# A change to a kernel

A Trainium2 kernel in raw Bass. Each change is traced through the code before it is run; then its result is given, and at the end why.

## The inputs

From the reference program:

~~~python
kernel_name = 'mk_adaln_attn_ffn_d1_seqx_r4_b85a25'
~~~

The reference program's inputs, by name, type and shape:

~~~text
x: float32 [64, 64, 512]
itok_B_1_198: int32 [64]
itok_B_0_6: int32 [64]
L0_cond_weights: float32 [200, 64, 64]
L0_attn_Wq: float32 [512, 512]
L0_attn_bq: float32 [512]
L0_attn_Wk: float32 [512, 256]
L0_attn_bk: float32 [256]
L0_attn_Wv: float32 [512, 256]
L0_attn_bv: float32 [256]
L0_attn_Wo: float32 [512, 512]
L0_attn_bo: float32 [512]
L0_attn_Wr: float32 [512, 16]
L0_attn_br: float32 [16]
L0_cond2_W: float32 [512, 512]
L0_cond2_A: float32 [8, 16, 512]
L0_cond2_Bm: float32 [8, 512, 16]
L0_cond2_scalings: float32 [8]
L0_ffn_gate_W_packed: int32 [4096, 256]
L0_ffn_gate_scales: float32 [4096, 16]
L0_ffn_up_W_packed: int32 [4096, 256]
L0_ffn_up_scales: float32 [4096, 16]
L0_ffn_down_W_packed: int32 [512, 2048]
L0_ffn_down_scales: float32 [512, 128]
~~~

## The kernel

This version passes the check below. Parts that the changes do not touch are left out, as marked.

~~~python
from contextlib import ExitStack
import numpy as np
import concourse.bass as bass
from concourse import mybir
F32 = mybir.dt.float32
F32R = mybir.dt.float32r
I32 = mybir.dt.int32
U32 = mybir.dt.uint32
BF16 = mybir.dt.bfloat16
ALU = mybir.AluOpType
ACT = mybir.ActivationFunctionType
AX_X = mybir.AxisListType.X
P = 128
HEADS, KV_HEADS, HD = 16, 8, 32
ROPE_THETA = 1000000.0
RANK, ADAPTERS = 16, 8
TOK = 256
# ... lines 18 to 24 left out
HI, LO = 0, 1
def split_product(passes):
    return [(HI, HI), (HI, LO), (LO, HI)]
THREE = split_product(3)
def build(nc, a, out):
    B, C, D = a["x"].shape
    NCP = a["gate_packed"].shape[0]
    KC = D // P
    NB = TOK // C
    NP = NB // 2
    NT = B // NB
# ... lines 36 to 51 left out
    with ExitStack() as ctx:
        def sem(name):
            return ctx.enter_context(nc.semaphore(name))
# ... lines 55 to 58 left out
        sb = sb_in(ctx)
# ... lines 60 to 66 left out
        with ExitStack() as token_stage:
            sb = sb_in(token_stage)
            ps = ps_in(token_stage)
            wq = sb("wq", [P, 2, KC, 512], F32R)
            wk = sb("wk", [P, 2, KC, 256], F32R)
            wv = sb("wv", [P, 2, KC, 256], F32R)
            wo = sb("wo", [P, 2, KC, 512], F32R)
# ... lines 74 to 82 left out
            cos = sb("cos", [P, C], F32)
            sin = sb("sin", [P, C], F32)
            identity = sb("identity", [P, P], F32)
# ... lines 86 to 96 left out
            x1 = sb("x1", [P, NP, D], F32)
# ... lines 98 to 100 left out
            rank = sb("rank", [NB * HEADS, C], F32)
            top8 = sb("top8", [NB * HEADS, 8], F32)
            key_bias = sb("key_bias", [NB * HEADS, C], BF16)
            bias_rows = sb("bias_rows", [2 * NB, KV_HEADS * C], BF16)
            rope_in = sb("rope_in", [P, 2, TOK], F32)
            rope_sin = sb("rope_sin", [P, 2, TOK], F32)
            qT = sb("qT", [P, 2, NB, 2, C], F32)
            kT = sb("kT", [P, 2, TOK], F32)
            v_sb = sb("v_sb", [P, 2, NP, KV_HEADS, HD], F32)
            with ExitStack() as staging:
# ... lines 111 to 121 stand in the diff
            h_out = sb("h_out", [P, 2, 2, TOK], F32R)
# ... lines 123 to 129 stand in the diff
            ps = ps_in(ffn_stage)
            w_slot = [sb(f"w_slot{k}", [P, 3, 2, 2, 512], F32R) for k in range(GB)]
            h_in = [sb(f"h_in{k}", [P, KC, 2, TILE], F32R) for k in range(2)]
# ... lines 133 to 151 left out
        x_ld = [sem("x_ld0"), sem("x_ld1")]
        proj_full = [sem("proj_full0"), sem("proj_full1")]
        proj_free = [sem("proj_free0"), sem("proj_free1")]
# ... lines 155 to 165 stand in the diff
        h_hi = sem("h_hi")
        h_stored = [sem("h_stored0"), sem("h_stored1")]
        packed_ld = [sem(f"packed_ld{m}") for m in range(3)]
        dq_step, w_used, w_step = sem("dq_step"), sem("w_used"), sem("w_step")
# ... lines 170 to 175 stand in the diff
        acc_ld = [sem("acc_ld0"), sem("acc_ld1")]
        acc_stored = [sem("acc_stored0"), sem("acc_stored1")]
        gate_full = [sem("gate_full0"), sem("gate_full1")]
        up_full = [sem("up_full0"), sem("up_full1")]
        down_done, down_full, acc_added = sem("down_done"), sem("down_full"), sem("acc_added")
        sq_done, gin_done, tanh_done, gval_done = sem("sq_done"), sem("gin_done"), sem("tanh_done"), sem("gval_done")
# ... lines 182 to 192 stand in the diff
            bank = BANK[name]
            def count(names):
# ... lines 195 to 206 stand in the diff
        def evacuated(eng, it, name):
            eng.wait_ge(proj_free[BANK[name]], uses_before(it, name) + 1 + PRIMED)
        RAW = [("wr", wr, HEADS), ("wk", wk, 256), ("wq", wq, 512), ("wv", wv, 256),
               ("wo", wo, 512), ("w2", w2, 512), ("wa", wa, P), ("wb", wb, None)]
# ... lines 211 to 221 left out
        def _(sp):
            for q in (*h_stored, x1_stored):
                sp.sem_inc(q, PRIMED)
            def passed():
                sp.sem_inc(sp_passed, 1)
            sp.dma_start(cond_of[0:C, :], a["cond_index"][0:1, :].to_broadcast([C, B // 2])).then_inc(index_ld, 16)
            sp.dma_start(cond_of[C:P, :], a["cond_index"][1:2, :].to_broadcast([C, B // 2])).then_inc(index_ld, 16)
            sp.dma_start(columns[:], a["columns"]).then_inc(index_ld, 16)
            sp.dma_start(x_in[:, 0], x_v[0]).then_inc(x_ld[0], 16)
# ... lines 231 to 247 left out
            def route(it, t):
                evacuated(sp, it, "z")
                passed()
                sp.dma_start(z_scr[t].rearrange("b h c -> h b c"), z_sb[:].rearrange("h (b c) -> h b c", c=C)).then_inc(z_stored, 16)
                sp.wait_ge(z_stored, (t + 1) * 16)
                passed()
                sp.dma_start(z_rows[:], z_scr[t].rearrange("b h c -> (b h) c")).then_inc(z_ld, 16)
# ... lines 255 to 261 left out
            def tail(it, f, half):
                for n in range(KC):
                    evacuated(sp, it, f"h{n}")
                    passed()
                    sp.dma_start(h_scr[f, :, n, :, half * TOK:(half + 1) * TOK], h_out[:, n % 2].bitcast(F32)).then_inc(h_stored[n % 2], 16)
            def iteration(it, f, par, more_x=True):
                t = it
                if more_x:
# ... lines 270 to 279 stand in the diff
                evacuated(sp, it, "o1")
                passed()
                sp.dma_start(x1_v[t], x1[:]).then_inc(x1_stored, 16)
            route(AHEAD, 0)
# ... lines 284 to 331 left out
            def pair_body(g, p, first=False, last_of_group=False, very_last=False):
                pair = g * NPAIR + p
                i0 = pair * 2
                s0 = p * 2
# ... lines 336 to 386 left out
        def _(pool):
            pool.sem_inc(w_step, PRIMED)
            def passed():
                pool.sem_inc(pool_passed, 1)
# ... lines 391 to 400 left out
            for q in range(B // 2):
                pool.indirect_dma_start(mix[:, q, :], None, cond_rows, bass.IndirectOffsetOnAxis(ap=cond_row[:, q:q + 1], axis=0)) \
                    .then_inc(gather_first if q < NP else gather_rest, 16)
            for m in range(3):
                load_packed(0, m)
            def weight_block(c, k, last):
# ... lines 407 to 409 left out
                pool.tensor_tensor(lut_v[:, par, :], lut_v[:, par, :], signed_scale[:, par, :].bitcast(F32), ALU.mult).then_inc(w_used, 1)
# ... lines 411 to 416 left out
                passed()
                pool.tensor_copy(w_parts[:, par, HI, :], lut_v[:, par, :]).then_inc(w_step, 1)
                pool.wait_ge(w_step, c * 12 + 2 * k + 1 + PRIMED)
                pool.tensor_tensor(w_parts[:, par, LO, :], lut_v[:, par, :], w_parts[:, par, HI, :].bitcast(F32), ALU.subtract).then_inc(w_step, 1)
                pool.wait_ge(w_step, c * 12 + 2 * k + 2 + PRIMED)
                passed()
                pool.dma_start(w_scr[c, :, m, nib], w_parts[:, par].bitcast(F32)).then_inc(w_stored[par], 16)
                if k == 5:
# ... lines 425 to 457 stand in the diff
            for k in range(6):
                weight_block(NCP - 1, k, True)
            for q in w_stored:
# ... lines 461 to 466 stand in the diff
            def products(out_ap, pairs, start=True, stop=True):
# ... lines 468 to 477 stand in the diff
                                        mix_tile[:, par, q].rearrange("p b c -> p (b c)"), start=True, stop=True)
                    ins.then_inc(done, 1)
            def routing(it):
                bank, done = ready(it, "z")
                evacuated(pe, it, "hs2")
                evacuated(pe, it, "hs3")
                products(bank[0:HEADS, 0:TOK], [(wr[:, i, c, :], hs[:, j, c, :]) for c in range(KC) for i, j in THREE]).then_inc(done, 1)
            def project(it, name, w):
                bank, done = ready(it, name)
                n = int(name[1])
                products(bank[:, 0:TOK], [(w[:, i, c, n * P:(n + 1) * P], hs[:, j, c, :]) for c in range(KC) for i, j in THREE]).then_inc(done, 1)
            def value(it, q):
                bank, done = ready(it, f"v{q}")
                products(bank[:, 0:256], [(hs[:, i, c, q * P:(q + 1) * P], wv[:, j, c, :]) for c in range(KC) for i, j in THREE]).then_inc(done, 1)
            def score(t, q):
                pe.wait_ge(scores_used, t * NP + q + PRIMED)
# ... lines 494 to 496 left out
                for i in range(4):
                    for b in range(2):
                        if i > 0:
                            pe.wait_ge(score_step, (t * NP + q) * 8 + 2 * (i - 1) + b + 1)
                        cols = slice(q * P + b * C, q * P + (b + 1) * C)
                        for gc in range(2):
                            ins = pe.matmul(scores[:, b, 4 * gc + i, :], qT[32 * i:32 * i + 32, gc, 2 * q + b].rearrange("p r c -> p (r c)"),
                                            kT[32 * i:32 * i + 32, gc, cols], start=False, stop=True,
# ... lines 505 to 511 stand in the diff
                ins.then_inc(pT_full, 1)
            def attend(t, par, q):
                pe.wait_ge(pT_used, t * NP + q + 1 + PRIMED)
                pe.wait_ge(pv_used, t * NP + q + PRIMED)
# ... lines 516 to 549 stand in the diff
                products(bank[:, 0:TOK], [(w2[:, i, c, n * P:(n + 1) * P], x1T[:, j, c, :]) for c in range(KC) for i, j in THREE], stop=False)
# ... lines 551 to 607 stand in the diff
            for name in ("k0", "k1"):
                project(AHEAD, name, wk)
            pe.wait_ge(raw_lo, SPLIT["wq"])
            for name in ("q0", "q1", "q2", "q3"):
                project(AHEAD, name, wq)
            pe.wait_ge(raw_lo, SPLIT["wv"])
            value(AHEAD, 0)
            value(AHEAD, 1)
            iteration(0, 0, 0, do_tail=False)
            pe.wait_ge(raw_lo, len(RAW))
            with pe.Fori(0, NT // 2 - 1) as n:
# ... lines 619 to 626 stand in the diff
                    pe.wait_ge(h_ld[par], (pair + 1) * 16)
                if j % 2 == 0:
# ... lines 629 to 631 left out
                for m, bank, done in ((0, gate, gate_full), (1, up, up_full)):
                    pairs = [(w_slot[k][:, m, nib, u, c * 256 + nib_n * P:c * 256 + (nib_n + 1) * P], h_in[par][:, 2 * c + nib, v, :])
                             for c in range(2) for nib in range(2) for u, v in THREE]
                    products(bank[j % 2][:], pairs).then_inc(done[j % 2], 1)
            def down_step(i, j, first=False):
                k, nib_n = j // 2, j % 2
                pe.wait_ge(inter_ready, i * NS + j + 1)
                for tc in range(NQ):
                    if j == 0 and not first:
                        pe.wait_ge(acc_added, (i - 1) * NQ + tc + 1)
                    for m, (u, v) in enumerate(THREE):
                        ins = pe.matmul(down[tc][:], inter_parts[:, j % 2, u, tc * P:(tc + 1) * P], w_slot[k][:, 2, nib_n, v, :],
                                        start=(j == 0 and m == 0), stop=(j == NS - 1 and m == 2))
                    if j == NS - 1:
                        ins.then_inc(down_full, 1)
                if j < NS - 1:
                    ins.then_inc(down_done, 1)
# ... lines 649 to 669 left out
        def _(act):
            act.sem_inc(pT_used, PRIMED)
            def split(j):
                stage, hi, lo = raw_views(j)
                act.wait_ge(raw_ld[j % 2], (j // 2 + 1) * 16)
                act.activation(hi, stage, ACT.Copy).then_inc(raw_hi, 1)
            def mix_diagonal(t, par):
# ... lines 677 to 684 stand in the diff
                bank = full_wait(act, it, "z")
                act.activation(z_sb[:], bank[0:HEADS, 0:TOK], ACT.Identity, bias=br[:, 0:1]).then_inc(proj_free[BANK["z"]], 1)
            def rope_bias(it, t, c):
                name = ROPE[c]
# ... lines 689 to 695 stand in the diff
                act.activation(probs[:, q], probs[:, q], ACT.Exp, scale=ATT_SCALE).then_inc(exp_done, 1)
# ... lines 697 to 709 stand in the diff
            def hidden(it, t, n):
                bank = full_wait(act, it, f"h{n}")
                act.wait_ge(h_stored[n % 2], (t * (KC // 2) + n // 2) * 16 + PRIMED)
                act.activation(h_out[:, n % 2, HI, :], bank[:, 0:TOK], ACT.Copy).then_inc(h_hi, 1)
            def iteration(t, par, do_tail=True, do_head=True):
# ... lines 715 to 753 stand in the diff
            rope_bias(AHEAD, 0, 0)
            rope_bias(AHEAD, 0, 1)
            split(3)
            for c in range(2, 6):
                rope_bias(AHEAD, 0, c)
            for j in range(4, len(RAW)):
                split(j)
            act.wait_ge(gather_rest, (B // 2 - NP) * 16)
            iteration(0, 0, do_tail=False)
# ... lines 763 to 788 left out
        def _(dve):
            for q in (*proj_free, scores_used, pv_used, turn_used):
                dve.sem_inc(q, PRIMED)
            def passed():
                dve.sem_inc(dve_passed, 1)
            dve.wait_ge(index_ld, 48)
            dve.tensor_scalar(cond_row[:], cond_of[:], float(C), columns[:, 0:1], ALU.mult, ALU.add).then_inc(cond_row_ready, 1)
            dve.memset(mix_tile[:], 0.0).then_inc(mix_cleared, 1)
            def dequantise(c, k):
                m, nib = k // 2, k % 2
                base = c * 36 + 6 * k
                if nib == 0:
                    dve.wait_ge(packed_ld[m], (c + 1) * (48 if m < 2 else 32))
                if k >= 2:
                    dve.wait_ge(w_step, c * 12 + 2 * k - 2 + PRIMED)
                elif k == 0:
                    dve.wait_ge(w_step, c * 12 + PRIMED)
                dve.tensor_scalar(magnitude[:], packed[:, m, :], 4 * nib, 7, ALU.logical_shift_right, ALU.bitwise_and).then_inc(dq_step, 1)
                dve.tensor_scalar(signed_scale[:, k % 2, :], packed[:, m, :], 28 - 4 * nib, -2 ** 31, ALU.logical_shift_left, ALU.bitwise_and).then_inc(dq_step, 1)
                dve.wait_ge(dq_step, base + 1)
                dve.tensor_scalar(lut_line[:], magnitude[:], 2.0, -8.0, ALU.mult, ALU.add).then_inc(dq_step, 1)
                dve.wait_ge(dq_step, base + 2)
                dve.tensor_tensor(signed_scale[:, k % 2, :], signed_scale[:, k % 2, :], scales[:, m, :].bitcast(I32), ALU.bitwise_xor).then_inc(dq_step, 1)
                dve.wait_ge(dq_step, base + 3)
                dve.scalar_tensor_tensor(lut_line[:], magnitude[:], -2.0, lut_line[:], ALU.add, ALU.max).then_inc(dq_step, 1)
                dve.wait_ge(dq_step, base + 5)
                dve.scalar_tensor_tensor(lut_v[:, k % 2, :], magnitude[:], 0.5, lut_line[:], ALU.mult, ALU.max).then_inc(dq_step, 1)
            def split(j):
# ... lines 817 to 837 stand in the diff
                dve.wait_ge(z_ld, (t + 1) * 16)
                dve.tensor_scalar(rank[:], z_rows[:], SIGMOID_ONE, SIGMOID_ZERO, ALU.min, ALU.max).then_inc(topk_step, 1)
                for r in range(TOPK // 8):
                    dve.wait_ge(topk_step, s0 + 2 * r + 1)
                    passed()
                    dve.max(top8[:], rank[:]).then_inc(topk_step, 1)
                    dve.wait_ge(topk_step, s0 + 2 * r + 2)
                    passed()
                    dve.match_replace(rank[:], top8[:], rank[:], PICKED).then_inc(topk_step, 1)
                dve.wait_ge(topk_step, s0 + steps)
                dve.tensor_scalar(key_bias[:], rank[:], PICKED / 2, MASKED, ALU.is_gt, ALU.mult).then_inc(bias_ready, 1)
            def value(it, par, q):
                bank = full_wait(dve, it, f"v{q}")
                dve.tensor_tensor(v_sb[:, par, q].rearrange("p g d -> p (g d)"), bank[:, 0:256], bv[:], ALU.add).then_inc(proj_free[BANK[f"v{q}"]], 1)
            def softmax_shift(t, q):
                dve.wait_ge(score_step, (t * NP + q) * 8 + 8)
                dve.tensor_reduce(row_max[:, q], scores[:], AX_X, ALU.max).then_inc(scores_max, 1)
                dve.wait_ge(scores_max, t * NP + q + 1)
                dve.tensor_tensor(probs[:, q].rearrange("p g b c -> p b g c"), scores[:],
                                  row_max[:, q].unsqueeze(3).to_broadcast([P, 2, KV_HEADS, C]), ALU.subtract).then_inc(scores_used, 1)
            def softmax_sum(t, q):
                dve.wait_ge(exp_done, t * NP + q + 1)
                dve.tensor_reduce(row_sum[:, q], probs[:, q].rearrange("p g b c -> p b g c"), AX_X, ALU.add).then_inc(sum_step, 1)
                dve.wait_ge(sum_step, (t * NP + q) * 2 + 1)
# ... lines 862 to 876 stand in the diff
                    dve.wait_ge(residual_ready, t + 1)
                dve.tensor_tensor(x1[:, q, :], bank[:], x1[:, q, :], ALU.add).then_inc(proj_free[BANK[f"o{q}"]], 1)
            def mask_ranks(it, t):
                bank = full_wait(dve, it, "xa")
                dve.tensor_tensor(xa[:].rearrange("p (b c) -> p b c", c=C), bank[:, 0:TOK].rearrange("p (b c) -> p b c", c=C),
                                  adapter_mask[:, bass.ds(t * NB, NB)].unsqueeze(2).to_broadcast([P, NB, C]), ALU.mult).then_inc(proj_free[BANK["xa"]], 1)
            def ranks_low(t):
                dve.wait_ge(xa_hi, t + 1)
                dve.tensor_tensor(xa_parts[:, LO, :], xa[:], xa_parts[:, HI, :].bitcast(F32), ALU.subtract).then_inc(xa_lo, 1)
            def hidden(t, n):
                dve.wait_ge(h_hi, t * KC + n + 1)
                dve.tensor_tensor(h_out[:, n % 2, LO, :], proj[BANK[f"h{n}"]][:, 0:TOK], h_out[:, n % 2, HI, :].bitcast(F32), ALU.subtract) \
                   .then_inc(proj_free[BANK[f"h{n}"]], 1)
# ... lines 890 to 941 stand in the diff
            dve.wait_ge(const_ld, N_CONST * 16)
# ... lines 943 to 959 stand in the diff
                split(j)
            iteration(0, 0, 0, 0, do_tail=False)
            with dve.Fori(0, NT // 2 - 1) as n:
                iteration(n * 2 + 1, 1, n, 3)
                iteration(n * 2 + 2, 0, n + 1, 0)
            iteration(NT - 1, 1, NT // 2 - 1, 3, do_head=False)
            mask_ranks(BEHIND, NT - 1)
            ranks_low(NT - 1)
            for n in range(KC):
                hidden(NT - 1, n)
            def add_down(i, pair, par):
                dve.wait_ge(acc_ld[par], (pair + 1) * 16)
                for tc in range(NQ):
                    dve.wait_ge(down_full, i * NQ + tc + 1)
                    dve.tensor_tensor(acc[par][:, tc, :], down[tc][:], acc[par][:, tc, :], ALU.add).then_inc(acc_added, 1)
            def ffn_tile(pair, par, first=False, block_c=None):
                i = pair * 2 + par
                for j in range(NS):
# ... lines 978 to 980 left out
                    dve.scalar_tensor_tensor(gate_in[:], gate_sq[:], 1.0 / GELU_CUBIC, gate[b][:], ALU.add, ALU.mult).then_inc(gin_done, 1)
# ... lines 982 to 1002 left out
def rope_tables(C):
# ... lines 1004 to 1006 left out
    cos, sin = np.cos(emb).astype(np.float32), np.sin(emb).astype(np.float32)
    sin = np.concatenate([-sin[:, :HD // 2], sin[:, HD // 2:]], axis=-1)
    return np.ascontiguousarray(np.tile(cos.T, (4, 1))), np.ascontiguousarray(np.tile(sin.T, (4, 1)))
def kernel(**inputs):
# ... lines 1011 to 1017 left out
    B, C, D = x.shape
    MLP = get("L0_ffn_gate_W_packed").shape[0]
    NCP = MLP // 256
    NB = TOK // C
# ... lines 1022 to 1035 left out
    cos, sin = rope_tables(C)
# ... lines 1037 to 1082 left out
~~~

## The check

Each version is built for the chip and then run in the instruction-level simulator with its race detector on. The run must end, and the outputs must be finite and agree with the reference within bounds. A version can fail by a data race, a semaphore race, a deadlock, NaN or inf, wrong values, a read of memory that it has not written, or a refusal by the build. The simulator fills memory that was never written with NaN and refuses most reads of bytes that still belong to an earlier tile. The race detector takes semaphore waits and drains, with what follows from them, as order. Queue order serves between TensorE's matmuls and transposes, except in the row-tile case below; on another engine it does not order a compute instruction's write after an earlier compute instruction's read, whatever the distance. It also counts as data races, when nothing orders them, two engines on one PSUM bank and 32-partition quadrant, reads included; two matmuls from different row tiles of one tiling mode into one bank and quadrant; and two Pool instructions in which different Q7 cores both read or both write the same 16 partitions, the cores being counted from each operand's start partition. A wait on an engine's compute instruction covers its earlier compute instructions. Most reads of SBUF or PSUM bytes last written under another tensor's name are refused, padding included.

## Change 1, to the kernel above

~~~diff
--- before.py
+++ after.py
@@ -111,11 +111,10 @@
                 w_stage = sb_in(staging)("w_stage", [P, 2, KC, 512], F32)
             probs = sb("probs", [P, NP, KV_HEADS, 2, C], F32)
             probsT = sb("probsT", [P, KV_HEADS, P], F32)
-            heads_out = sb("heads_out", [P, NP, 2, KV_HEADS, HD], F32)
+            attnT = sb("attnT", [P, NP, 2, KC, P], F32R)
             row_max = sb("row_max", [P, NP, 2, KV_HEADS], F32)
             row_sum = sb("row_sum", [P, NP, 2, KV_HEADS], F32)
             row_inv = sb("row_inv", [P, NP, 2, KV_HEADS], F32)
-            attnT = sb("attnT", [P, 2, KC, P], F32R)
             x1T = sb("x1T", [P, 2, KC, TOK], F32R)
             xa = sb("xa", [P, TOK], F32)
             xa_parts = sb("xa_parts", [P, 2, TOK], F32R)
@@ -123,7 +122,7 @@
             proj = [ps(f"proj{i}", [P, 512], F32) for i in range(2)]
             scores = ps("scores", [P, 2, KV_HEADS, C], F32)
             pT = ps("pT", [P, KV_HEADS, P], F32)
-            pv = ps("pv", [P, 2, KV_HEADS, HD], F32)
+            pv = ps("pv", [P, 2, 2, 2, C], F32)
             turn = ps("turn", [P, KC, P], F32)
         with ExitStack() as ffn_stage:
             sb = sb_in(ffn_stage)
@@ -155,11 +154,11 @@
         hs_hi = sem("hs_hi")
         z_stored, z_ld = sem("z_stored"), sem("z_ld")
         topk_step, bias_ready, bias_stored, bias_ld = sem("topk_step"), sem("bias_ready"), sem("bias_stored"), sem("bias_ld")
-        rope_turned, rope_parts, rope_done = sem("rope_turned"), sem("rope_parts"), sem("rope_done")
+        rope_step, rope_done = sem("rope_step"), sem("rope_done")
         scores_max, scores_used = sem("scores_max"), sem("scores_used")
-        exp_done, sum_step = sem("exp_done"), sem("sum_step")
+        exp_done, sum_step, probs_ready = sem("exp_done"), sem("sum_step"), sem("probs_ready")
         pT_full, pT_used = sem("pT_full"), sem("pT_used")
-        pv_full, pv_used = sem("pv_full"), sem("pv_used")
+        pv_full, pv_hi, pv_used = sem("pv_full"), sem("pv_hi"), sem("pv_used")
         turn_full, turn_hi, turn_used = sem("turn_full"), sem("turn_hi"), sem("turn_used")
         residual_ready, x1_stored = sem("residual_ready"), sem("x1_stored")
         xa_hi, xa_lo = sem("xa_hi"), sem("xa_lo")
@@ -170,6 +169,7 @@
         w_stored = [sem("w_stored0"), sem("w_stored1")]
         pool_passed = sem("pool_passed")
         dve_passed = sem("dve_passed")
+        pe_passed = sem("pe_passed")
         sp_passed = sem("sp_passed")
         slot_ld = [sem(f"slot_ld{k}") for k in range(GB)]
         h_ld = [sem("h_ld0"), sem("h_ld1")]
@@ -182,11 +182,10 @@
         inter_done, inter_hi, inter_ready = sem("inter_done"), sem("inter_hi"), sem("inter_ready")
         TAIL = ["xa", "h0", "h1", "h2", "h3"]
         HEAD = ["hs0", "hs1", "hs2", "hs3", "z", "k0", "k1", "q0", "q1", "q2", "q3", "v0", "v1"]
-        USES = TAIL + ["hs0", "hs1", "hs2", "hs3", "z", "k0", "k1", "o0", "q0", "q1", "q2", "q3", "o1", "v0", "v1"]
+        USES = ["hs0", "hs1", "hs2", "hs3", "xa", "z", "h0", "h1", "h2", "h3", "k0", "k1", "q0", "q1", "o0",
+                "q2", "q3", "o1", "v0", "v1"]
         BANK = {name: n % 2 for n, name in enumerate(USES)}
-        TURNS = ["o0", "x0", "o1", "x1"]
         ROPE = ("k0", "k1", "q0", "q1", "q2", "q3")
-        NTURN = len(TURNS)
         PRIMED = 1
         FIRST, AHEAD, BEHIND = 0, "ahead", "behind"
         def uses_before(it, name):
@@ -195,12 +194,15 @@
                 return sum(BANK[x] == bank for x in names)
             if isinstance(it, str) and it == AHEAD:
                 return count(HEAD[:HEAD.index(name)])
+            before = USES[:USES.index(name)]
+            if isinstance(it, int) and it == 0:
+                return count(HEAD) + count([x for x in before if x not in TAIL])
             start = count(HEAD) - count(TAIL)
             if isinstance(it, str) and it == BEHIND:
                 return start + (NT - 1) * count(USES) + count(TAIL) + count(["o0", "o1"]) + count(TAIL[:TAIL.index(name)])
             if isinstance(it, int) and it == NT - 1:
-                return start + it * count(USES) + count([x for x in USES[:USES.index(name)] if x not in HEAD])
-            return start + it * count(USES) + count(USES[:USES.index(name)])
+                return start + it * count(USES) + count([x for x in before if x not in HEAD])
+            return start + it * count(USES) + count(before)
         def full_wait(eng, it, name):
             eng.wait_ge(proj_full[BANK[name]], uses_before(it, name) + 1)
             return proj[BANK[name]]
@@ -270,10 +272,12 @@
                     sp.wait_ge(residual_ready, t + 1)
                     passed()
                     sp.dma_start(x_in[:, par], x_v[t + 2]).then_inc(x_ld[par], 16)
+                last = isinstance(it, int) and it == NT - 1
+                if not last:
+                    route(it, t + 1)
                 if f is not None:
                     tail(it, f, 1 - par)
-                if not (isinstance(it, int) and it == NT - 1):
-                    route(it, t + 1)
+                if not last:
                     bias(t + 1)
                 evacuated(sp, it, "o0")
                 passed()
@@ -425,33 +429,23 @@
                     for q in w_stored:
                         pool.wait_ge(q, (c + 1) * 48)
                         passed()
-            def rope(t, c):
-                pool.wait_ge(rope_turned, t * 6 + c + 1)
-                for tab, buf in ((cos, rope_in), (sin, rope_sin)):
-                    v = buf[:, c % 2, :].rearrange("p (b c) -> p b c", c=C)
-                    ins = pool.tensor_tensor(v, v, tab[:].unsqueeze(1).to_broadcast([P, NB, C]), ALU.mult)
-                ins.then_inc(rope_parts, 1)
-            def iteration(t, par, c, k0, do_head=True):
+            def iteration(t, par, c, k0):
                 pool.wait_ge(x1_stored, t * 16 + PRIMED)
                 passed()
-                pool.wait_ge(turn_used, t * NTURN + PRIMED)
+                pool.wait_ge(turn_used, t * NP + PRIMED)
                 passed()
                 for q in range(NP):
                     ins = pool.tensor_tensor(x1[:, q, :], x_in[:, par, q, :], bo[:], ALU.add)
                 ins.then_inc(residual_ready, 1)
                 for n in range(3):
-                    if do_head:
-                        rope(t + 1, 2 * n)
-                        rope(t + 1, 2 * n + 1)
                     weight_block(c, k0 + n, False)
             pool.wait_ge(const_ld, N_CONST * 16)
-            for c in range(6):
-                rope(0, c)
+            pool.wait_ge(x_ld[0], 16)
             iteration(0, 0, 0, 0)
             with pool.Fori(0, NT // 2 - 1) as n:
                 iteration(n * 2 + 1, 1, n, 3)
                 iteration(n * 2 + 2, 0, n + 1, 0)
-            iteration(NT - 1, 1, NT // 2 - 1, 3, do_head=False)
+            iteration(NT - 1, 1, NT // 2 - 1, 3)
             with pool.Fori(NF, NCP - 1) as c:
                 for k in range(6):
                     weight_block(c, k, False)
@@ -461,6 +455,8 @@
                 pool.wait_ge(q, NCP * 48)
         @block.tensor
         def _(pe):
+            def passed():
+                pe.sem_inc(pe_passed, 1)
             def ready(it, name):
                 pe.wait_ge(proj_free[BANK[name]], uses_before(it, name) + PRIMED)
                 return proj[BANK[name]], proj_full[BANK[name]]
@@ -468,10 +464,10 @@
                 for n, (lhsT, rhs) in enumerate(pairs):
                     ins = pe.matmul(out_ap, lhsT, rhs, start=(start and n == 0), stop=(stop and n == len(pairs) - 1))
                 return ins
-            def mixing(it, t, tt, par):
+            def mixing(it, t, tt, par, chunks):
                 pe.wait_ge(x_ld[par], (tt + 1) * 16)
                 pe.wait_ge(mix_ready, t * 2 + 2)
-                for c in range(KC):
+                for c in chunks:
                     bank, done = ready(it, f"hs{c}")
                     for q in range(NP):
                         ins = pe.matmul(bank[:, q * P:(q + 1) * P], x_in[:, par, q, c * P:(c + 1) * P],
@@ -505,7 +501,7 @@
                                             skip_group_check=True, tile_position=(32 * i, 0))
                         ins.then_inc(score_step, 1)
             def turn_probs(t, q):
-                pe.wait_ge(exp_done, t * NP + q + 1)
+                pe.wait_ge(probs_ready, t * NP + q + 1)
                 pe.wait_ge(pT_used, t * NP + q + PRIMED)
                 for g in range(KV_HEADS):
                     ins = pe.transpose(pT[:, g, :], probs[:, q, g].rearrange("p b c -> p (b c)"), identity[:])
@@ -516,34 +512,30 @@
                 if q == 0:
                     evacuated(pe, t - 1 if not (isinstance(t, int) and t == 0) else AHEAD, "v0")
                     evacuated(pe, t - 1 if not (isinstance(t, int) and t == 0) else AHEAD, "v1")
+                passed()
                 for b in range(2):
                     if b == 1:
                         pe.wait_ge(pv_step, t * NP + q + 1)
+                        passed()
                     rows = slice(b * C, (b + 1) * C)
                     for g in range(KV_HEADS):
-                        ins = pe.matmul(pv[:, b, g, :], probsT[rows, g, :], v_sb[rows, par, q, g, :],
-                                        start=True, stop=True, tile_position=(b * C, 0))
+                        gc, i = g // 4, g % 4
+                        ins = pe.matmul(pv[32 * i:32 * i + 32, gc, :, b, :], v_sb[rows, par, q, g, :], probsT[rows, g, :],
+                                        start=True, stop=True, tile_position=(b * C, 32 * i))
                     ins.then_inc(pv_step if b == 0 else pv_full, 1)
-            def turn_heads(t, q):
-                pe.wait_ge(pv_used, t * NP + q + 1 + PRIMED)
-                pe.wait_ge(turn_used, t * NTURN + TURNS.index(f"o{q}") + PRIMED)
-                for b in range(2):
-                    for gc in range(2):
-                        ins = pe.transpose(turn[:, 2 * gc:2 * gc + 2, b * C:(b + 1) * C], heads_out[:, q, b, 4 * gc:4 * gc + 4, :].rearrange("p g d -> p (g d)"), identity[:])
-                ins.then_inc(turn_full, 1)
             def turn_rows(it, t, q):
                 evacuated(pe, it, f"o{q}")
-                pe.wait_ge(turn_used, t * NTURN + TURNS.index(f"x{q}") + PRIMED)
+                pe.wait_ge(turn_used, t * NP + q + PRIMED)
                 for c in range(KC):
                     ins = pe.transpose(turn[:, c, :], x1[:, q, c * P:(c + 1) * P], identity[:])
                 ins.then_inc(turn_full, 1)
             def out_proj(it, t, q):
                 bank, done = ready(it, f"o{q}")
-                pe.wait_ge(turn_used, t * NTURN + TURNS.index(f"o{q}") + 1 + PRIMED)
-                products(bank[:], [(attnT[:, i, c, :], wo[:, j, c, :]) for c in range(KC) for i, j in THREE]).then_inc(done, 1)
+                pe.wait_ge(pv_used, t * NP + q + 1 + PRIMED)
+                products(bank[:], [(attnT[:, q, i, c, :], wo[:, j, c, :]) for c in range(KC) for i, j in THREE]).then_inc(done, 1)
             def adapter_ranks(it, t):
                 bank, done = ready(it, "xa")
-                pe.wait_ge(turn_used, (t + 1) * NTURN + PRIMED)
+                pe.wait_ge(turn_used, (t + 1) * NP + PRIMED)
                 products(bank[:, 0:TOK], [(wa[:, i, c, :], x1T[:, j, c, :]) for c in range(KC) for i, j in THREE]).then_inc(done, 1)
             def hidden_main(it, n):
                 bank, done = ready(it, f"h{n}")
@@ -551,57 +543,58 @@
             def hidden_adapter(n):
                 products(proj[BANK[f"h{n}"]][:, 0:TOK], [(wb[:, i, n * P:(n + 1) * P], xa_parts[:, j, :]) for i, j in THREE],
                          start=False).then_inc(proj_full[BANK[f"h{n}"]], 1)
-            def tail(it, t):
-                adapter_ranks(it, t)
+            def hidden_first(it, t):
                 hidden_main(it, 0)
                 hidden_main(it, 1)
                 pe.wait_ge(xa_lo, t + 1)
                 hidden_adapter(0)
                 hidden_adapter(1)
-            def tail_rest(it):
+            def hidden_rest(it):
                 for n in (2, 3):
                     hidden_main(it, n)
                     hidden_adapter(n)
             def iteration(t, par, tt_next, do_tail=True, do_head=True):
                 it = t
                 pe.wait_ge(bias_ld, (t + 1) * 16)
-                pe.wait_ge(rope_done, (t + 1) * 6)
+                pe.wait_ge(rope_done, (t + 1) * 3)
                 score(t, 0)
-                if do_tail:
-                    tail(it, t - 1)
+                if do_head:
+                    mixing(it, t + 1, tt_next, 1 - par, (0, 1))
                 score(t, 1)
+                if do_head:
+                    mixing(it, t + 1, tt_next, 1 - par, (2, 3))
                 turn_probs(t, 0)
                 if do_tail:
-                    tail_rest(it)
-                if do_head:
-                    mixing(it, t + 1, tt_next, 1 - par)
+                    adapter_ranks(it, t - 1)
+                if do_head:
+                    routing(it)
+                if do_tail:
+                    hidden_first(it, t - 1)
                 attend(t, par, 0)
                 turn_probs(t, 1)
-                if do_head:
-                    routing(it)
+                if do_tail:
+                    hidden_rest(it)
+                if do_head:
                     project(it, "k0", wk)
-                turn_heads(t, 0)
-                if do_head:
                     project(it, "k1", wk)
                 attend(t, par, 1)
+                if do_head:
+                    project(it, "q0", wq)
+                    project(it, "q1", wq)
                 if not do_tail:
                     pe.wait_ge(raw_lo, SPLIT["wo"])
                 out_proj(it, t, 0)
                 if do_head:
-                    project(it, "q0", wq)
-                    project(it, "q1", wq)
-                turn_rows(it, t, 0)
-                turn_heads(t, 1)
-                if do_head:
                     project(it, "q2", wq)
                     project(it, "q3", wq)
+                turn_rows(it, t, 0)
                 out_proj(it, t, 1)
                 if do_head:
                     value(it, 0)
                     value(it, 1)
                 turn_rows(it, t, 1)
             pe.wait_ge(const_made, 1)
-            mixing(AHEAD, 0, 0, 0)
+            mixing(AHEAD, 0, 0, 0, range(KC))
             pe.wait_ge(raw_lo, SPLIT["wr"])
             routing(AHEAD)
             pe.wait_ge(raw_lo, SPLIT["wk"])
@@ -619,8 +612,9 @@
                 iteration(n * 2 + 1, 1, n + 1)
                 iteration(n * 2 + 2, 0, n + 1)
             iteration(NT - 1, 1, 0, do_head=False)
-            tail(BEHIND, NT - 1)
-            tail_rest(BEHIND)
+            adapter_ranks(BEHIND, NT - 1)
+            hidden_first(BEHIND, NT - 1)
+            hidden_rest(BEHIND)
             def gate_up(i, g, pair, j, par, first):
                 k, nib_n = j // 2, j % 2
                 if j == 0:
@@ -677,8 +671,8 @@
                 for b in range(2):
                     rows = slice(b * C, (b + 1) * C)
                     act.activation(mix_tile[rows, par, :, b, :], mix[rows, bass.ds(t * NP, NP), :], ACT.Copy).then_inc(mix_ready, 1)
-            def mixed(it, t):
-                for c in range(KC):
+            def mixed(it, chunks):
+                for c in chunks:
                     bank = full_wait(act, it, f"hs{c}")
                     act.activation(hs[:, HI, c, :], bank[:, 0:TOK], ACT.Copy).then_inc(hs_hi, 1)
             def logits(it):
@@ -689,7 +683,7 @@
                 bank = full_wait(act, it, name)
                 bias = bk[:, c:c + 1] if c < 2 else bq[:, c - 2:c - 1]
                 if c >= 2:
-                    act.wait_ge(rope_done, t * 6 + c - 1)
+                    act.wait_ge(rope_done, t * 3 + c // 2)
                 act.activation(rope_in[:, c % 2, :], bank[:, 0:TOK], ACT.Identity, bias=bias).then_inc(proj_free[BANK[name]], 1)
             def exp(t, q):
                 act.wait_ge(scores_used, t * NP + q + 1 + PRIMED)
@@ -697,13 +691,12 @@
             def probs_turned(t, q):
                 act.wait_ge(pT_full, t * NP + q + 1)
                 act.activation(probsT[:], pT[:], ACT.Copy).then_inc(pT_used, 1)
-            def turned(t, name, dst):
-                act.wait_ge(turn_full, t * NTURN + TURNS.index(name) + 1)
-                act.activation(dst, turn[:], ACT.Copy).then_inc(turn_hi, 1)
-            def heads_turned(t, q):
-                turned(t, f"o{q}", attnT[:, HI])
-            def rows_turned(t, q):
-                turned(t, f"x{q}", x1T[:, HI, :, q * P:(q + 1) * P])
+            def heads_high(t, q):
+                act.wait_ge(pv_full, t * NP + q + 1)
+                act.activation(attnT[:, q, HI].rearrange("p k n -> p (k n)"), pv[:].rearrange("p g r b c -> p (g r b c)"), ACT.Copy).then_inc(pv_hi, 1)
+            def rows_high(t, q):
+                act.wait_ge(turn_full, t * NP + q + 1)
+                act.activation(x1T[:, HI, :, q * P:(q + 1) * P], turn[:], ACT.Copy).then_inc(turn_hi, 1)
             def ranks(it):
                 evacuated(act, it, "xa")
                 act.activation(xa_parts[:, HI, :], xa[:], ACT.Copy).then_inc(xa_hi, 1)
@@ -715,39 +708,39 @@
                 it = t
                 if do_head:
                     mix_diagonal(t + 1, 1 - par)
+                    mixed(it, (0, 1))
                 exp(t, 0)
-                if do_tail:
-                    ranks(it)
-                    hidden(it, t - 1, 0)
-                    hidden(it, t - 1, 1)
+                if do_head:
+                    mixed(it, (2, 3))
                 probs_turned(t, 0)
                 exp(t, 1)
                 if do_tail:
+                    ranks(it)
+                if do_head:
+                    logits(it)
+                if do_tail:
+                    hidden(it, t - 1, 0)
+                    hidden(it, t - 1, 1)
+                heads_high(t, 0)
+                probs_turned(t, 1)
+                if do_tail:
                     hidden(it, t - 1, 2)
                     hidden(it, t - 1, 3)
                 if do_head:
-                    mixed(it, t + 1)
-                probs_turned(t, 1)
-                if do_head:
-                    logits(it)
                     rope_bias(it, t + 1, 0)
-                heads_turned(t, 0)
-                if do_head:
                     rope_bias(it, t + 1, 1)
-                    rope_bias(it, t + 1, 2)
-                    rope_bias(it, t + 1, 3)
-                rows_turned(t, 0)
-                heads_turned(t, 1)
-                if do_head:
-                    rope_bias(it, t + 1, 4)
-                    rope_bias(it, t + 1, 5)
-                rows_turned(t, 1)
+                heads_high(t, 1)
+                if do_head:
+                    for c in range(2, 6):
+                        rope_bias(it, t + 1, c)
+                rows_high(t, 0)
+                rows_high(t, 1)
             act.wait_ge(mix_cleared, 1)
             act.wait_ge(gather_first, NP * 16)
             mix_diagonal(0, 0)
             split(0)
             split(1)
-            mixed(AHEAD, 0)
+            mixed(AHEAD, range(KC))
             act.wait_ge(const_ld, N_CONST * 16)
             logits(AHEAD)
             split(2)
@@ -817,21 +810,26 @@
                 stage, hi, lo = raw_views(j)
                 dve.wait_ge(raw_hi, j + 1)
                 dve.tensor_tensor(lo, stage, hi.bitcast(F32), ALU.subtract).then_inc(raw_lo, 1)
-            def mixed(t):
-                for c in range(KC):
+            def mixed(t, chunks):
+                for c in chunks:
                     name = f"hs{c}"
                     dve.wait_ge(hs_hi, t * KC + c + 1)
                     dve.tensor_tensor(hs[:, LO, c, :], proj[BANK[name]][:, 0:TOK], hs[:, HI, c, :].bitcast(F32), ALU.subtract) \
                        .then_inc(proj_free[BANK[name]], 1)
-            def rope_turn(it, t, c):
-                evacuated(dve, it, ROPE[c])
-                passed()
-                dve.stream_shuffle(rope_sin[:, c % 2, :], rope_in[:, c % 2, :], [(i + HD // 2) % HD for i in range(HD)]).then_inc(rope_turned, 1)
-            def rope_add(t, c):
-                dve.wait_ge(rope_parts, t * 6 + c + 1)
-                dst = kT[:, c, :].rearrange("p (b c) -> p b c", c=C) if c < 2 else qT[:, (c - 2) // 2, :, (c - 2) % 2, :]
-                turned_parts = [buf[:, c % 2, :].rearrange("p (b c) -> p b c", c=C) for buf in (rope_in, rope_sin)]
-                dve.tensor_tensor(dst, *turned_parts, ALU.add).then_inc(rope_done, 1)
+            def rope(it, t, n):
+                def by_position(buf):
+                    return buf[:].rearrange("p k (b c) -> p (k b) c", c=C)
+                s0 = (t * 3 + n) * 3
+                for c in (2 * n, 2 * n + 1):
+                    evacuated(dve, it, ROPE[c])
+                    passed()
+                dve.stream_shuffle(rope_sin[:], rope_in[:], [(i + HD // 2) % HD for i in range(HD)]).then_inc(rope_step, 1)
+                dve.wait_ge(rope_step, s0 + 1)
+                dve.tensor_tensor(by_position(rope_in), by_position(rope_in), cos[:].unsqueeze(1).to_broadcast([P, 2 * NB, C]), ALU.mult).then_inc(rope_step, 1)
+                dve.tensor_tensor(by_position(rope_sin), by_position(rope_sin), sin[:].unsqueeze(1).to_broadcast([P, 2 * NB, C]), ALU.mult).then_inc(rope_step, 1)
+                dve.wait_ge(rope_step, s0 + 3)
+                dst = kT[:].rearrange("p k (b c) -> p k b c", c=C) if n == 0 else qT[:, n - 1].rearrange("p b r c -> p r b c")
+                dve.tensor_tensor(dst, *(buf[:].rearrange("p k (b c) -> p k b c", c=C) for buf in (rope_in, rope_sin)), ALU.add).then_inc(rope_done, 1)
             def top_keys(t):
                 steps = 2 * TOPK // 8 + 1
                 s0 = t * steps
@@ -862,15 +860,16 @@
                 dve.reciprocal(row_inv[:, q], row_sum[:, q]).then_inc(sum_step, 1)
             def normalise(t, q):
                 dve.wait_ge(sum_step, (t * NP + q) * 2 + 2)
-                dve.wait_ge(pv_full, t * NP + q + 1)
-                dve.tensor_tensor(heads_out[:, q], pv[:], row_inv[:, q].unsqueeze(3).to_broadcast([P, 2, KV_HEADS, HD]), ALU.mult).then_inc(pv_used, 1)
-            def turned(t, name, hi, lo):
-                dve.wait_ge(turn_hi, t * NTURN + TURNS.index(name) + 1)
+                pr = probs[:, q].rearrange("p g b c -> p b g c")
+                dve.tensor_tensor(pr, pr, row_inv[:, q].unsqueeze(3).to_broadcast([P, 2, KV_HEADS, C]), ALU.mult).then_inc(probs_ready, 1)
+            def heads_low(t, q):
+                dve.wait_ge(pv_hi, t * NP + q + 1)
+                dve.tensor_tensor(attnT[:, q, LO].rearrange("p k n -> p (k n)"), pv[:].rearrange("p g r b c -> p (g r b c)"),
+                                  attnT[:, q, HI].rearrange("p k n -> p (k n)").bitcast(F32), ALU.subtract).then_inc(pv_used, 1)
+            def rows_low(t, q):
+                dve.wait_ge(turn_hi, t * NP + q + 1)
+                hi, lo = (x1T[:, u, :, q * P:(q + 1) * P] for u in (HI, LO))
                 dve.tensor_tensor(lo, turn[:], hi.bitcast(F32), ALU.subtract).then_inc(turn_used, 1)
-            def heads_turned(t, q):
-                turned(t, f"o{q}", *(attnT[:, u] for u in (HI, LO)))
-            def rows_turned(t, q):
-                turned(t, f"x{q}", *(x1T[:, u, :, q * P:(q + 1) * P] for u in (HI, LO)))
             def add_residual(it, t, q):
                 bank = full_wait(dve, it, f"o{q}")
                 if q == 0:
@@ -890,52 +889,43 @@
             def iteration(t, par, c, k0, do_tail=True, do_head=True):
                 it = t
                 softmax_shift(t, 0)
+                if do_head:
+                    mixed(t + 1, (0, 1))
+                softmax_sum(t, 0)
+                normalise(t, 0)
+                if do_head:
+                    mixed(t + 1, (2, 3))
+                softmax_shift(t, 1)
                 if do_tail:
                     mask_ranks(it, t - 1)
+                softmax_sum(t, 1)
+                if do_tail:
                     ranks_low(t - 1)
-                softmax_sum(t, 0)
+                normalise(t, 1)
                 if do_tail:
                     hidden(t - 1, 0)
                     hidden(t - 1, 1)
-                softmax_shift(t, 1)
+                dequantise(c, k0)
+                heads_low(t, 0)
                 if do_tail:
                     hidden(t - 1, 2)
                     hidden(t - 1, 3)
                 if do_head:
-                    mixed(t + 1)
-                normalise(t, 0)
-                softmax_sum(t, 1)
-                dequantise(c, k0)
-                if do_head:
-                    rope_turn(it, t + 1, 0)
-                heads_turned(t, 0)
-                if do_head:
-                    rope_turn(it, t + 1, 1)
-                    rope_add(t + 1, 0)
-                normalise(t, 1)
-                if do_head:
-                    rope_add(t + 1, 1)
+                    rope(it, t + 1, 0)
+                    top_keys(t + 1)
+                heads_low(t, 1)
+                if do_head:
+                    rope(it, t + 1, 1)
                 add_residual(it, t, 0)
-                if do_head:
-                    rope_turn(it, t + 1, 2)
                 dequantise(c, k0 + 1)
                 if do_head:
-                    rope_turn(it, t + 1, 3)
-                    rope_add(t + 1, 2)
-                rows_turned(t, 0)
-                heads_turned(t, 1)
-                if do_head:
-                    rope_add(t + 1, 3)
-                    rope_turn(it, t + 1, 4)
-                    rope_turn(it, t + 1, 5)
-                    rope_add(t + 1, 4)
-                    top_keys(t + 1)
+                    rope(it, t + 1, 2)
+                rows_low(t, 0)
                 add_residual(it, t, 1)
                 if do_head:
-                    rope_add(t + 1, 5)
                     value(it, 1 - par, 0)
                     value(it, 1 - par, 1)
-                rows_turned(t, 1)
+                rows_low(t, 1)
                 dequantise(c, k0 + 2)
             split(0)
             split(1)
@@ -943,17 +933,13 @@
             dve.tensor_copy(batch_rows[:], batch_rows_f[:])
             dve.tensor_scalar(adapter_mask[:], adapter_of[:], columns[:, 1:2], adapter_scale[:, 0:1],
                               ALU.is_equal, ALU.mult).then_inc(const_made, 1)
-            mixed(0)
+            mixed(0, range(KC))
             split(2)
-            rope_turn(AHEAD, 0, 0)
-            rope_turn(AHEAD, 0, 1)
-            rope_add(0, 0)
-            rope_add(0, 1)
+            rope(AHEAD, 0, 0)
             split(3)
             top_keys(0)
-            for c in range(2, 6):
-                rope_turn(AHEAD, 0, c)
-                rope_add(0, c)
+            rope(AHEAD, 0, 1)
+            rope(AHEAD, 0, 2)
             value(AHEAD, 0, 0)
             value(AHEAD, 0, 1)
             for j in range(4, len(RAW)):
~~~

### Trace

1. Hunks in order.
 - SBUF: `heads_out` goes; `attnT` becomes `[P, NP, 2, KC, P]` and moves up.
 - PSUM: `pv` becomes `[P, 2, 2, 2, C]`.
 - Semaphores: `rope_turned` and `rope_parts` go; `rope_step`, `probs_ready`, `pv_hi`, `pe_passed` come.
 - `USES` is reordered, `TURNS` goes, and `uses_before` gains a case for 0.
 - SP: `route` runs before `tail`.
 - Pool: rope removed, `x_ld[0]` wait added, `turn_used` counted by NP.
 - PE: mixing in halves, `attend` writes transposed heads, `turn_heads` removed, tail split, order changed.
 - ACT: `heads_high`, `rows_high`, `mixed` by chunks.
 - DVE: `rope` whole, `normalise` on probs, `heads_low`, `rows_low`, new order.

2. Sizes. The scores view and `b * C` rows fit C=64, NB=4, NP=2, KC=4. `pv` is 512 fp32, 2048 B, one bank as before. `w_stage` is 16384 B. Old overlay: probs 8192 + probsT 4096 + heads_out 4096, then attnT 4096. New: 8192 + 4096 + attnT 8192. The total is unchanged.

3. Does `attnT[:, 0]` now overwrite live `w_stage` bytes? ACT writes it after `pv_full`, which follows `probs_ready`, an increment that DVE makes after its `split(j)` loop. ACT's own splits precede that on the same chain. Ordered.

4. Bank counts. Bank 0 in an iteration: hs0, hs2, xa, h0, h2, k0, q0, o0, q3, v0 (10). Bank 1: hs1, hs3, z, h1, h3, k1, q1, q2, o1, v1 (10). HEAD gives 6 and 7, TAIL 3 and 2, so start is 3 and 5. Trip 1 bank 0: 3+10=13, and really 6 + 7 uses of trip 0 = 13. Bank 1: 5+10=15, really 7+8. Trip 0, hs0: special case gives 6; the general formula would give 3, so the case is needed. Trip 0, o0: 6 + 4 = 10. NT-1 drops HEAD names, and BEHIND adds TAIL and o0/o1. AHEAD: q2 is bank 1 after q1 and q3 bank 0 after q0, the same per-bank order. PE issues in the `USES` order.

5. `attend`. Output `pv[32i:32i+32, gc, :, b, :]` is 32 × 128 elements; lhsT is v `[64, 32]`, rhs `probsT[rows, g, :]` `[64, 128]`. Column (r, c) lands at gc·256 + r·128 + b·64 + c. Flattened, chunk 2gc+r and column b·64+c. The removed transpose wrote `turn[:, 2gc + r, b*C + c]` with partition 32i+d. Same layout, so `wo` chunks match. A split output against a flat input had a precedent in that removed transpose.

6. Row tiles 0 and 64 both write this bank and its quadrants. Are they ordered? `pe.wait_ge(pv_step, t * NP + q + 1)` waits for the last b=0 matmul. The next q waits `pv_used`. The Trainium skill's PSUM page says a start clears bits, not data, over bank × quadrant; every product here is complete in one instruction, so nothing is lost. Column tile 32i equals the output's start partition, and row tile b·64 the operands'.

7. Readers of `pv`: ACT waits `pv_full`, DVE waits `pv_hi`, PE waits `pv_used`. No overlap in the bank. `out_proj` waits `pv_used` at t·2+q+1+1, which covers HI and LO. Next-trip writes to `attnT[:, q]` wait the next `pv_full`, after `out_proj` on PE.

8. `normalise`. It waits sum_step +2, so the reduce that reads probs and the reciprocal are complete before the in-place write. PE waits `probs_ready`. Rewriting probs or `row_inv` next trip: DVE has waited `pv_hi`, which follows the transposes, and these follow `normalise`. `row_sum` is guarded by the +2 wait.

9. Rope. `rope_step` gets 3 per call; s0=(3t+n)·3, waits s0+1 before overwriting `rope_in`, s0+3 before the add. Call 0: 1, 3; call 1: 4, 6. ACT's c=2 waits 3t+1, c=4 waits 3t+2. For c=0 no wait stands: is the old add finished? ACT's earlier `exp` waited `scores_used` from a DVE instruction after the last trip's rope. Ordered. `rope_sin` follows the same chain. kT is rewritten after `softmax_shift(t, 1)` waited all scores. The destination `p r b c` for qT agrees with c−2 = 2(n−1)+r. PE waits (t+1)·3. cos and sin have DVE's `const_ld` wait.

10. Waits gone with Pool rope. At t=0 Pool releases `residual_ready` early, and SP then refills `x_in[:, 0]` for tile 2. Could mixing of tile 0 still read it? SP first ran `route(AHEAD, 0)`, whose z evacuation (bank 1 at 2+1+1=4) follows routing, after mixing on PE. Closed. Pool's own x_in read: t=0 has `x_ld[0]`; t=1 waits `turn_used` 3, whose `turn_rows` follow `mixing(0, 1, …)`, which waited `x_ld[1]`. A middle trip is alike.

11. x1 and turn. `turn_used` gains 2 a trip; Pool waits 2t+1, so both transposes of t−1 have read x1. `rows_high` writes x1T after `turn_full`, behind `hidden_rest` on PE. `adapter_ranks(t-1)` waits 2t+1, both rows.

12. hs: `mixed` on ACT waits `proj_full` of hs0, after PE's `value` of the previous trip. xa_parts: `ranks` waits the new xa, after the old `hidden_adapter(3)`.

13. Cycle hunt, middle trip. DVE `shift0` → PE `score1`; ACT mixed(0,1) → `exp0` → DVE `normalise0` → PE `turn_probs0` → ACT → `exp1`. xa full → DVE `mask_ranks` → ACT `ranks`, `logits` → h1's bank; DVE `ranks_low` after `exp1`'s sum → adapters. Of this trip's work on other engines `attend0` needs only `pT_used`; `turn_probs1` needs `normalise1`, ahead of `heads_low0`. ACT hidden 2 needs SP's store of h0: SP's route needs only z, and tail comes before `bias`, while `top_keys` comes after DVE hidden 3. k0, k1 → rope 0; `attend1` → q0, q1 → rope 1; ACT's evacuation of q0 → o0 → `add_residual(0)` → q3 → rope 2 → rows 0; o1 → `add_residual(1)` frees v1's bank → rows 1. Does `dequantise(k0)` wait on this trip's Pool? For k=3 it needs 12c+5, block 1 of the trip before. No cycle.

14. First and last trips: without tail, o0 still waits q0; without head, the remaining waits shrink with the counts. The FFN opening waits at 284 to 331 are left out, so any use of a removed name there cannot be seen.

15. Operands: ACT and DVE read PSUM and write F32R in SBUF; DVE has one PSUM input. `stream_shuffle` now covers `[P, 2, TOK]`, contiguous; the Trainium skill does not say this is barred.

16. No fault found. The riskiest changed access is the pair of row tiles into one `pv` bank, closed by the `pv_step` wait; next is the early x_in refill, closed by `route(AHEAD, 0)`. A pass is forecast.

Verdict before the run: it passes the check (chance of passing: 83 in 100).

### Result

The version passed the check.

## Why change 1 passed

A near version failed with a data race:

~~~text
RaceCondition: Single-core race (core 0)
WRITE(attnT) without proper synchronization with prior op READ(attnT) which is PE instruction #271, but this WRITE is only synchronized with PE instructions through #244.
Prior Instruction I-1920 :  PE Matmult out=[dt.float32@proj0_set:[[512, 128], [1, 512]]] in=[dt.float32r@wo_set:[[4096, 128], [1, 512]], dt.float32r@attnT_set+512:[[1024, 128], [1, 128]]] start_tensor_calc=False stop_tensor_calc=False tile_size=(128, 128) tile_position=(0, 0) 
[cut]
~~~

From that version to this one (the hunks that bear on the fault; 3 others are left out):

~~~diff
--- before.py
+++ after.py
@@ -112,5 +112,5 @@
             probs = sb("probs", [P, NP, KV_HEADS, 2, C], F32)
             probsT = sb("probsT", [P, KV_HEADS, P], F32)
-            attnT = sb("attnT", [P, 2, KC, P], F32R)
+            attnT = sb("attnT", [P, NP, 2, KC, P], F32R)
             row_max = sb("row_max", [P, NP, 2, KV_HEADS], F32)
             row_sum = sb("row_sum", [P, NP, 2, KV_HEADS], F32)
@@ -528,5 +533,5 @@
                 bank, done = ready(it, f"o{q}")
                 pe.wait_ge(pv_used, t * NP + q + 1 + PRIMED)
-                products(bank[:], [(attnT[:, i, c, :], wo[:, j, c, :]) for c in range(KC) for i, j in THREE]).then_inc(done, 1)
+                products(bank[:], [(attnT[:, q, i, c, :], wo[:, j, c, :]) for c in range(KC) for i, j in THREE]).then_inc(done, 1)
             def adapter_ranks(it, t):
                 bank, done = ready(it, "xa")
@@ -689,5 +694,5 @@
             def heads_high(t, q):
                 act.wait_ge(pv_full, t * NP + q + 1)
-                act.activation(attnT[:, HI].rearrange("p k n -> p (k n)"), pv[:].rearrange("p g r b c -> p (g r b c)"), ACT.Copy).then_inc(pv_hi, 1)
+                act.activation(attnT[:, q, HI].rearrange("p k n -> p (k n)"), pv[:].rearrange("p g r b c -> p (g r b c)"), ACT.Copy).then_inc(pv_hi, 1)
             def rows_high(t, q):
                 act.wait_ge(turn_full, t * NP + q + 1)
@@ -860,6 +865,6 @@
             def heads_low(t, q):
                 dve.wait_ge(pv_hi, t * NP + q + 1)
-                dve.tensor_tensor(attnT[:, LO].rearrange("p k n -> p (k n)"), pv[:].rearrange("p g r b c -> p (g r b c)"),
-                                  attnT[:, HI].rearrange("p k n -> p (k n)").bitcast(F32), ALU.subtract).then_inc(pv_used, 1)
+                dve.tensor_tensor(attnT[:, q, LO].rearrange("p k n -> p (k n)"), pv[:].rearrange("p g r b c -> p (g r b c)"),
+                                  attnT[:, q, HI].rearrange("p k n -> p (k n)").bitcast(F32), ALU.subtract).then_inc(pv_used, 1)
             def rows_low(t, q):
                 dve.wait_ge(turn_hi, t * NP + q + 1)
~~~

The most breakable place is `attnT`. PE issues `attend(t, par, 1)`, then `project` for q0 and q1, and only then `out_proj(it, t, 0)`. The q=1 writers wait on `pv_full` and `pv_hi`, which rest on that `attend`. They can therefore run before `out_proj` of q=0 reads.

The near version had one `attnT` for both q, and nothing ordered that write after the read. The message fits. The read goes to proj0, the bank of o0. `attnT_set+512` with the first `wo` chunk is the LO, HI product of chunk 0, third in `out_proj`. The writer of LO is `heads_low` on DVE. If only matmuls are counted, #244 as the last of `attend`, plus 24 for q0 and q1, plus 3, gives #271.

In the passing version `attnT[:, q, ...]` gives each q its own half. The next write to the same half waits for the next trip's `pv_full`, which PE reaches after this trip's `out_proj`. A wait on an engine's compute instruction covers its earlier compute instructions; that rule is from the check's text.

The kernel before the change kept one buffer safely. There `out_proj(it, t, 0)` came before `turn_heads(t, 1)`, whose `turn_full` ACT awaited. On a chip the near version could overwrite q=0 heads; not run.

The trace in hindsight. The forecast was right. Step 7 decided it: it takes `out_proj`'s `pv_used` wait and closes reuse of `attnT[:, q]` by the next `pv_full`. It never sets the q=1 write against the `out_proj` read of q=0, the pair that the new first index separates, so the reason for the second half stays unsaid. Recounted: 10 uses per bank, starts 3 and 5, 8192 B for the new `attnT`, rope waits s0+1 and s0+3, all as stated. Step 14 left the FFN opening open as unprinted; the pass settles it for the simulator. The pass also agrees with steps 6 and 10 on the row tiles and the early `x_in` refill.

To carry over. When PE work is reordered so that the producer for q=1 is issued before the consumer of q=0, check that a buffer shared by both q is indexed by q or that its second writer waits for the first reader.
